# A change to a kernel

A Trainium2 kernel in raw Bass. Each change is traced through the code before it is run; then its result is given, and at the end why.

## The inputs

The reference program's inputs, by name, type and shape:

~~~text
L0_attn_x: float32 [32, 256, 128]
L0_attn_Wkqv: float32 [16, 128, 264]
L0_attn_bkqv: float32 [16, 264]
L0_attn_Wp: float32 [128, 128]
L0_attn_bp: float32 [128]
L0_ffn_gate_w: float32 [16, 128]
L0_ffn_e_bias: float32 [16]
L0_ffn_gate_proj: float32 [16, 64, 128]
L0_ffn_up_proj: float32 [16, 64, 128]
L0_ffn_down_proj: float32 [16, 128, 64]
L0_ffn_shared_gate_w: float32 [64, 128]
L0_ffn_shared_up_w: float32 [64, 128]
L0_ffn_shared_down_w: float32 [128, 64]
L1_attn_wq: float32 [128, 128]
L1_attn_wk: float32 [128, 128]
L1_attn_wv: float32 [128, 128]
L1_attn_wo: float32 [128, 128]
L1_ffn_w1: float32 [128, 512]
L1_ffn_b1: float32 [512]
L1_ffn_w2: float32 [512, 128]
L1_ffn_b2: float32 [128]
~~~

## The kernel

This version passes the check below. Parts that the changes do not touch are left out, as marked.

~~~python
from contextlib import ExitStack
import concourse.bass as bass
from concourse import mybir
ALU = mybir.AluOpType
ACT = mybir.ActivationFunctionType
F32 = mybir.dt.float32
BF16 = mybir.dt.bfloat16
F32R = mybir.dt.float32r
AX_X = mybir.AxisListType.X
P = 128
H = 16
DH = P // H
N = 256
TB = N // P
# ... lines 15 to 25 left out
CHUNK = 512
TC = CHUNK // P
# ... lines 28 to 35 left out
def after(engine, semaphore, count):
    if isinstance(count, int) and count <= 0:
        return
    engine.wait_ge(semaphore, count)
# ... lines 40 to 52 left out
def load_and_fold(nc, io, keep, tiles):
    with ExitStack() as stack:
# ... lines 55 to 72 left out
        bank = [m.ps(f"prep{i}", [P, 512]) for i in range(8)]
# ... lines 74 to 77 left out
        x_in = [m.sem(f"x_in{half}") for half in range(2)]
        ones_set, rounded = m.sem("ones_set"), m.sem("rounded")
        split, hi_done = m.sem("fold_split"), m.sem("weights_rounded")
# ... lines 81 to 124 left out
        with nc.Block() as block:
            @block.sync
            def _(sp):
                sp.dma_start(keep.ident, io["consts"][:, C_IDENT:C_IDENT + P]).then_inc(ident_in, 16)
# ... lines 129 to 215 left out
            def _(act):
# ... lines 217 to 220 left out
                for n, (kind, parts, cols, items, dst) in enumerate(jobs):
# ... lines 222 to 226 left out
                    if kind == ROUND:
                        src = src.rearrange("p (a b) -> p a b", a=dst[0].shape[1])
                        nc.scalar.copy(dst[0], src).then_inc(hi_done, 1)
# ... lines 230 to 234 left out
                    else:
                        src = src.rearrange("p (a b) -> p a b", a=dst.shape[1])
                        nc.scalar.copy(dst, src).then_inc(read_by_act, 1)
# ... lines 238 to 241 left out
            def _(dve):
# ... lines 243 to 255 left out
                for n, (kind, parts, cols, items, dst) in enumerate(jobs):
# ... lines 257 to 267 left out
                    if kind == ROUND:
                        hi, lo = dst
                        his += 1
                        dve.wait_ge(hi_done, his)
# ... lines 272 to 303 left out
def causal_attention(nc, keep, batches):
    pairs = batches // 2
    PT = 2 * TB
# ... lines 307 to 315 left out
    with ExitStack() as stack:
        m = Names(nc, stack)
        xh = m.sb("xh0", [P, PT, P])
        xTs = m.sb("xTs0", [P, W2])
# ... lines 320 to 338 left out
        o_ps = m.ps("o_ps0", [P, 512])
        misc = m.ps("misc0", [P, 512])
        set_up, cleared, stats_done = m.sem("set_up"), m.sem("cleared"), m.sem("stats_done1")
        v_cleared, var_done, mv_kept = m.sem("v_cleared0"), m.sem("var_done1"), m.sem("mv_kept1")
        xh_done, xh_turned, xTs_done = m.sem("xh_done"), m.sem("xh_turned"), m.sem("xTs_done")
# ... lines 344 to 348 left out
        o_copied, o_turned, rec_done, attn_done = m.sem("o_copied"), m.sem("o_turned"), m.sem("rec_done"), m.sem("attn_done")
        attn_turned, attnT_done, proj_ready, res_done = m.sem("attn_turned"), m.sem("attnT_done"), m.sem("proj_ready"), m.sem("res_done")
# ... lines 351 to 361 left out
        def pe_turn_x(pe, p):
            pe.wait_ge(xh_done, (p + 1) * PT)
            after(pe, res_done, p - 1)
            for t in range(PT):
                last = nc.tensor.transpose(misc[:, t * P:(t + 1) * P], xh[:, t, :], keep.ident)
            last.then_inc(xh_turned, 1)
# ... lines 368 to 424 left out
        def pe_turn_back(pe, p, t, makes):
            pe.wait_ge(o_copied, (p + 1) * GROUPS)
# ... lines 427 to 443 left out
        def act_xT(act, p):
            act.wait_ge(xh_turned, p + 1)
            after(act, v_ready, p)
            after(act, x_split, p)
            nc.scalar.copy(xTs[:, :], misc[:, :]).then_inc(xTs_done, 1)
# ... lines 449 to 453 left out
        def act_fold(act, p, h):
            act.wait_ge(g_ready, p * H + h + 1)
            after(act, g_split, p * H + h - 1)
            nc.scalar.copy(g_all[:, h % 2, :], g_ps[:, :]).then_inc(g_taken, 1)
        def act_exp(act, p, s):
# ... lines 459 to 461 left out
            for q in range(4 if kind == 0 else 2):
                at = slice(q, q + 1) if kind == 0 else slice(2 * q, 2 * q + 2)
# ... lines 464 to 467 left out
        def act_attnT(act, p):
            act.wait_ge(attn_turned, p + 1)
            after(act, proj_ready, p)
            nc.scalar.copy(attnT[:, :], misc[:, :]).then_inc(attnT_done, 1)
# ... lines 472 to 474 left out
        def pool_split_x(pool, p, i):
            pool.wait_ge(xTs_done, p + 1)
            after(pool, s_ready, (p - 1) * SLOTS)
            pool_round(x_hi[:, i, :], xTs[:, :]).then_inc(x_rounded, 1)
            pool.wait_ge(x_rounded, p + 1)
            pool.wait_ge(v_ready, p + 1)
            nc.gpsimd.tensor_tensor(x_lo[:, i, :], xTs[:, :], x_hi[:, i, :], ALU.subtract).then_inc(x_split, 1)
# ... lines 482 to 524 left out
        def dve_copy_o(dve, p, g):
            dve.wait_ge(pv_done, (p * GROUPS + g + 1) * 2)
            after(dve, o_turned, p * PT)
            nc.vector.tensor_copy(o[:, :, g, :], o_ps[:, :].rearrange("p (a n) -> p a n", a=2)).then_inc(o_copied, 1)
# ... lines 529 to 537 left out
        def dve_residual(dve, p):
# ... lines 539 to 541 left out
            nc.vector.tensor_tensor(xs, misc[:, :].rearrange("p (t d) -> p t d", t=PT), xs, ALU.add
                                    ).then_inc(res_done, 1)
# ... lines 544 to 562 left out
        END = pairs - 1
        with nc.Block() as block:
# ... lines 565 to 631 left out
            def _(pool):
                nc.gpsimd.memset(xh[:, :, P - 1:P], 1.0).then_inc(set_up, 1)
# ... lines 634 to 651 left out
            def _(dve):
# ... lines 653 to 655 left out
                def body(p, i, first, last):
                    for s in range(SLOTS):
                        if not first and s == PROJECT_AT + 1:
                            dve.wait_ge(res_done, p)
# ... lines 660 to 690 left out
                dve.wait_ge(res_done, pairs)
# ... lines 692 to 710 left out
def moe(nc, keep, tiles):
# ... lines 712 to 716 left out
    RING, LAG, PIECE, XRING = 3, 2, 2, 4
# ... lines 718 to 729 left out
    with ExitStack() as stack:
        m = Names(nc, stack)
        xh = m.sb("xh1", [P, 2, TC, P])
        xTs = m.sb("xTs1", [P, XRING, CHUNK])
# ... lines 734 to 763 left out
        misc = m.ps("misc1", [P, 512])
        y_ps = m.ps("y_ps", [P, 512])
        xh_done, xh_turned, xTs_done = m.sem("xh_done1"), m.sem("xh_turned1"), m.sem("xTs_done1")
# ... lines 767 to 773 left out
        down_done, res_done, stats_done = m.sem("down_done"), m.sem("res_done2"), m.sem("stats_done2")
        var_done, ahead_done = m.sem("var_done2"), m.sem("ahead_done")
        def pe_turn_x(pe, c):
            if c == 1:
                pe.wait_ge(ahead_done, TC)
            else:
                pe.wait_ge(xh_done, TC if c == 0 else c * TC)
                after(pe, l_copied, c)
            if c >= 4:
                pe.wait_ge(wT_done, c // 2)
            into = y_ps if c == 1 else misc
            for t in range(TC):
                last = nc.tensor.transpose(into[:, t * P:(t + 1) * P], xh[:, c % 2, t, :], keep.ident)
            last.then_inc(xh_turned, 1)
# ... lines 788 to 823 left out
        def act_xT(act, c):
            act.wait_ge(xh_turned, c + 1)
            after(act, x_split, c - XRING + 1)
            after(act, l_ready, c - XRING + 1)
            nc.scalar.copy(xTs[:, c % XRING, :], misc[:, :]).then_inc(xTs_done, 1)
        def act_logits(act, c):
            act.wait_ge(l_ready, c + 1)
            after(act, scored, c // 2 - 2)
            nc.scalar.copy(logits[:, c // 2 % 2, c % 2 * TC:(c % 2 + 1) * TC, :],
                           misc[:, 0:TC * E].rearrange("p (t e) -> p t e", t=TC)).then_inc(l_copied, 1)
# ... lines 834 to 841 left out
        def act_wT(act, r):
            act.wait_ge(w_turned, r + 1)
            after(act, w_written, 16 * r)
            nc.scalar.copy(wT[:, :], misc[0:2 * E, :]).then_inc(wT_done, 1)
        def act_round_x(act, c):
            wait_turned_copy(act, c)
            after(act, g_ready, (c - 1) * BLOCKS)
            nc.scalar.copy(x_hi[:, c % 2, :], xTs[:, c % XRING, :]).then_inc(x_rounded, 1)
# ... lines 850 to 853 left out
        def dve_route(dve, r, part):
# ... lines 855 to 868 left out
            if part == 0:
# ... lines 870 to 875 left out
                half = choice[:, :, :].rearrange("p t (q a) -> p (t q) a", a=2)
# ... lines 877 to 910 left out
            else:
# ... lines 912 to 914 left out
                for i in range(2):
                    at = slice(i * TC, (i + 1) * TC)
# ... lines 917 to 921 left out
        def dve_ahead(dve):
# ... lines 923 to 926 left out
            dve.wait_ge(xh_turned, 2)
            nc.vector.tensor_copy(xTs[:, 1, :], y_ps[:, :]).then_inc(ahead_done, 1)
        def dve_residual(dve, c):
            dve.wait_ge(down_done, (c + 1) * BLOCKS)
            xs = keep.x[:, c * TC:(c + 1) * TC, :]
            nc.vector.tensor_tensor(xs, y_ps[:, :].rearrange("p (t d) -> p t d", t=TC), xs, ALU.add).then_inc(res_done, 1)
        def dve_stats(dve, c):
            dve.wait_ge(res_done, c + 1)
# ... lines 935 to 940 left out
        with nc.Block() as block:
# ... lines 942 to 976 left out
            def _(act):
# ... lines 978 to 989 left out
                for n in range(LAST):
# ... lines 991 to 994 left out
                    if n - 1 in turn_x_at:
                        act_xT(act, turn_x_at[n - 1])
# ... lines 997 to 1075 left out
def hyperbolic_attention_and_mlp(nc, io, keep, y_dram, batches):
    GROUP = 4
    GROUPS = H // GROUP
    HP = H // 2
    PITCH = 64
    DROWS = 3 * DH + 4
    IROW, IROWS = 32, 6
    NORM_Q, NORM_K = 3 * DH, 3 * DH + 2
    W2 = 2 * N
    RING = 12
    TURN = 3
    PRODUCTS = (0, 1, 2, 3, 4, 5, 6)
    SUMS_BEHIND = {5: (0,), 6: (2, 4)}
    ROWS_BY_SCALAR = (0, 3)
    EARLY_ROWS = 5
    VALUES_AT = (2, 3, 4, 5)
# ... lines 1092 to 1098 stand in the diff
        m = Names(nc, stack)
        xh = m.sb("xh3", [P, TB, P])
        xTs = m.sb("xTs3", [P, 2, N])
        sq = m.sb("sq", [P, TB, 2 * P])
        sides = m.sb("sides", [P, TB, 2, H])
        signs = m.sb("signs", [P, 2, TB, 2, H])
        rows = m.sb("rows", [P, 2, TB, H, PITCH], F32R)
        rowsT = m.sb("rowsT", [P, RING, 2, N], F32R)
        u = m.sb("u", [P, RING, 2 * W2])
        spare = m.sb("spare", [P, HP, 2 * W2])
        v = m.sb("v3", [P, TURN, TB, H, ROWS])
        o = m.sb("o3", [P, TURN, GROUPS, N])
        rec = m.sb("rec3", [P, TB, H])
        attn = m.sb("attn3", [P, TB, P])
        attnT = m.sb("attnT3", [P, N])
        part_stats = m.sb("part_stats3", [P, TURN, TB, 6])
        part_mv = m.sb("part_mv3", [P, TURN, TB, 2])
        eps = m.sb("eps4", [P, 1])
        std4 = m.sb("std4", [P, TURN, TB])
        rstd4 = m.sb("rstd4", [P, TURN, TB])
        xh4 = m.sb("xh4", [P, TURN, TB, P])
        hidden = m.sb("hidden", [P, WB, N])
# ... lines 1121 to 1128 left out
        o_ps = m.ps("o_ps3", [P, 512])
        r_ps = [m.ps(f"r_ps{n}", [P, 512]) for n in range(2)]
        misc = m.ps("misc3", [P, 512])
        spread = lambda at, n, form, **by: r_ps[1][:, at:at + n].rearrange(form, **by)
# ... lines 1133 to 1137 left out
        S_ = m.sem
        zeroed, v_cleared, stats_done = S_("zeroed"), S_("v_cleared"), S_("stats_done3")
        var_done = S_("var_done3")
        xh_done, xh_turned, xT_done, qkv_ready = S_("xh_done3"), S_("xh_turned3"), S_("xT_done3"), S_("qkv_ready")
        hi_done, qkv_taken = S_("hi_done"), S_("qkv_taken")
        norm2_done, gap_done = S_("norm2_done"), S_("gap_done")
        sides_done, inverse_done, masked_done, far_done = S_("sides_done"), S_("inverse_done"), S_("masked_done"), S_("far_done")
        inv_hi_done, rows_done, rows_turned, rowsT_done = S_("inv_hi_done"), S_("rows_done"), S_("rows_turned"), [S_(f"rowsT_done{n}") for n in range(2)]
        pair_ready, dist_done, u_done = S_("pair_ready"), S_("dist_done"), S_("u_done")
        raised = S_("raised")
        prod_done, root_done, ln_done, w_done, pv_done = S_("prod_done"), S_("root_done"), S_("ln_done"), S_("w_done"), S_("pv_done3")
        sum_landed = [S_(f"sum_landed{n}") for n in range(HP // 2)]
        o_copied, o_turned, rec_done, attn_done = S_("o_copied3"), S_("o_turned3"), S_("rec_done3"), S_("attn_done3")
# ... lines 1151 to 1157 stand in the diff
            after(engine, sum_landed[p // 2], 16 * (b + 1))
        def slot(i, p):
            return (i * HP + p) % RING
        def next_pair(b, p, one_after):
            if p + 1 < HP:
                return b, p + 1
# ... lines 1164 to 1170 stand in the diff
                last = nc.tensor.transpose(misc[:, j * P:(j + 1) * P], xh[:, j, :], keep.ident)
# ... lines 1172 to 1177 stand in the diff
                             stop=True).then_inc(qkv_ready, 1)
        def pe_turn_rows(pe, b, p):
            if p == 0:
                pe.wait_ge(rows_done, b + 1)
                after(pe, relu_done, 2 * (b - 4) - 1)
            after(pe, rowsT_done[p % 2], b * (HP // 2) + p // 2)
            for side in range(2):
                for j in range(TB):
                    at = (side * TB + j) * P
                    src = rows[:, side, j, 2 * p:2 * p + 2, :].rearrange("p h f -> p (h f)").bitcast(F32)
                    last = nc.tensor.transpose(r_ps[p % 2][:, at:at + P], src, keep.ident)
            last.then_inc(rows_turned, 1)
        def pe_pairs(pe, b, p, i):
            pe.wait_ge(rowsT_done[p % 2], b * (HP // 2) + p // 2 + 1)
            after(pe, dist_done, b * HP + p)
            after(pe, u_done, b * HP + p)
            for j in range(TB):
                for ps, r0, n in ((d_ps, 0, DROWS), (i_ps, IROW, IROWS)):
                    for e in range(2):
                        at = slice(e * PITCH + r0, e * PITCH + r0 + n)
                        last = nc.tensor.matmul(ps[:, e * W2 + j * N:e * W2 + (j + 1) * N],
                                                rowsT[at, slot(i, p), 1, j * P:(j + 1) * P],
                                                rowsT[at, slot(i, p), 0, :],
                                                start=True, stop=True)
            last.then_inc(pair_ready, 1)
        def pe_values(pe, b, g, i):
            pe.wait_ge(w_done, b * HP + 2 * g + 2)
            if g == 0:
                pe.wait_ge(qkv_taken, (b + 1) * TB)
            if g % 2 == 0:
                after(pe, o_copied, b * 2 + g // 2)
            if g == 0:
                after(pe, y_done, b - 3)
            for j in range(TB):
                for q in range(GROUP):
                    out = o_ps[q * ROWS:(q + 1) * ROWS, (g % 2) * N:(g % 2 + 1) * N]
                    at = q % 2 * W2 + j * N
                    last = nc.tensor.matmul(out, v[:, i, j, g * GROUP + q, :],
                                            u[:, slot(i, 2 * g + q // 2), at:at + N],
                                            start=(j == 0), stop=(j == TB - 1), skip_group_check=True)
            last.then_inc(pv_done, 1)
        def pe_turn_o(pe, b, j, i, users):
            pe.wait_ge(o_copied, (b + 1) * 2)
            pe.wait_ge(hi_done, users * TB)
            pe.wait_ge(qkv_taken, users * TB)
            after(pe, attn_done, b * TB + j)
            for g in range(GROUPS):
                last = nc.tensor.transpose(misc[:, g * P:(g + 1) * P], o[:, i, g, j * P:(j + 1) * P], keep.ident)
            last.then_inc(o_turned, 1)
        def pe_turn_attn(pe, b):
            pe.wait_ge(attn_done, (b + 1) * TB)
            for j in range(TB):
                last = nc.tensor.transpose(misc[:, j * P:(j + 1) * P], attn[:, j, :], keep.ident)
            last.then_inc(attn_turned, 1)
        def pe_project(pe, b):
            pe.wait_ge(attnT_done, b + 1)
            for j in range(TB):
# ... lines 1235 to 1240 stand in the diff
                                 skip_group_check=True)
        def pe_fold_w1(pe):
            pe.wait_ge(weights_in, 16 * 5)
            nc.tensor.matmul(o_ps[:, :], zsum[:, :], w1_rows[:, :], start=True, stop=False)
            nc.tensor.matmul(o_ps[:, :], last_row[:, :], b1_row[:, :], start=False, stop=True).then_inc(w1_ready, 1)
        def pe_turn_x4(pe, b, i, to, into):
            pe.wait_ge(xh4_done, (b + 1) * TB)
            for j in range(TB):
                last = nc.tensor.transpose(to[:, into + j * P:into + (j + 1) * P], xh4[:, i, j, :], keep.ident)
            last.then_inc(x4_turned, 1)
# ... lines 1251 to 1256 stand in the diff
                w = half * HW + n
                last = nc.tensor.matmul(r_ps[half][:, n * N:(n + 1) * N], w1[:, w * P:(w + 1) * P], xTs[:, 1, :], start=True,
                                        stop=True)
            last.then_inc(h_ready, 1)
        def pe_y(pe, b, copies):
            pe.wait_ge(o_copied, copies)
            pe.wait_ge(relu_done, 2 * (b + 1))
            after(pe, y_done, b)
            for j in range(TB):
                out = o_ps[:, N + j * P:N + (j + 1) * P]
                for w in range(WB):
                    last = nc.tensor.matmul(out, hidden[:, w, j * P:(j + 1) * P], w2[:, w, :], start=(j == 0 and w == 0),
                                            stop=(w == WB - 1), skip_group_check=True)
            last.then_inc(y_ready, 1)
        def act_norm(act, b):
            after(act, xh_turned, b)
            for j in range(TB):
                t = b * TB + j
                nc.scalar.activation(xh[:, j, :], keep.x[:, t, :], ACT.Identity, bias=keep.shift_col(t),
                                     scale=keep.rstd_col(t)).then_inc(xh_done, 1)
        def act_xT(act, b):
# ... lines 1278 to 1289 stand in the diff
            after(act, norm2_done, b)
            by_head = lambda n: misc[:, n * P:(n + 1) * P].rearrange("p (h e) -> p h e", h=H)
            twice = lambda n: by_head(n).unsqueeze(2).to_broadcast([P, H, 2, DH])
            first = rows[:, 0, j, :, 0:2 * DH].rearrange("p h (n e) -> p h n e", n=2)
# ... lines 1294 to 1296 left out
            nc.scalar.activation(sq[:, j, :], misc[:, 0:2 * P], ACT.Square).then_inc(hi_done, 1)
        def copy_rows(engine, b, p, i):
            engine.wait_ge(rows_turned, b * HP + p + 1)
            after(engine, pair_ready, b * HP + p - RING + 1)
            dst = rowsT[:, slot(i, p), :, :].rearrange("p s n -> p (s n)")
            src = r_ps[p % 2][:, :]
            ins = nc.scalar.copy(dst, src) if engine is nc.scalar else nc.vector.tensor_copy(dst, src)
            ins.then_inc(rowsT_done[p % 2], 1)
        def act_roots(act, b, p, i):
# ... lines 1306 to 1309 left out
            else:
                act.wait_ge(u_done, b * HP + p + 1)
# ... lines 1312 to 1315 left out
        def act_weights(act, b, p, i, logarithm):
# ... lines 1317 to 1321 left out
            else:
                act.wait_ge(ln_done, b * HP + p + 1)
                nc.scalar.activation(pair, pair, ACT.Exp, scale=-1.0 if whole else -2.0).then_inc(w_done, 1)
        def act_attnT(act, b):
            act.wait_ge(attn_turned, b + 1)
            after(act, proj_ready, b)
            nc.scalar.copy(attnT[:, :], misc[:, 0:N]).then_inc(attnT_done, 1)
        def act_fold_w1(act):
            act.wait_ge(w1_ready, 1)
            act.wait_ge(rows_set, 2)
            nc.scalar.copy(w1[:, :], o_ps[:, :]).then_inc(w1_folded, 1)
# ... lines 1333 to 1342 stand in the diff
            dst = hidden[:, half * HW:(half + 1) * HW, :].rearrange("p w n -> p (w n)")
            nc.scalar.activation(dst, r_ps[half][:, :], ACT.Relu).then_inc(relu_done, 1)
        def pool_sum(pool, b, p, i):
            pool.wait_ge(root_done, b * HP + p + 2)
            at = slot(i, p)
            nc.gpsimd.dma_start(u[:, at:at + 2, :], spare[:, p:p + 2, :], accum_op=ALU.add).then_inc(sum_landed[p // 2], 16)
        def pool_product(pool, b, p, i):
            pool.wait_ge(u_done, b * HP + p + 1)
# ... lines 1351 to 1356 left out
        def pool_norm(pool, b):
            pool.wait_ge(xh_turned, b)
            for j in range(TB):
                t = b * TB + j
                nc.gpsimd.tensor_scalar(xh[:, j, :], keep.x[:, t, :], keep.rstd_col(t), keep.shift_col(t),
                                        ALU.mult, ALU.add).then_inc(xh_done, 1)
        def pool_norm4(pool, b, i):
            pool.wait_ge(rstd4_done, b + 1)
            after(pool, x4_turned, b - TURN + 1)
            for j in range(TB):
                nc.gpsimd.tensor_scalar(xh4[:, i, j, 0:P - 1], keep.x[:, b * TB + j, 0:P - 1], part_mv[:, i, j, 0:1],
                                        rstd4[:, i, j:j + 1], ALU.subtract, ALU.mult).then_inc(xh4_done, 1)
            pool.wait_ge(xh4_done, (b + 1) * TB)
            xs = keep.x[:, b * TB:(b + 1) * TB, :]
            nc.gpsimd.tensor_tensor(xs, xs, keep.biases[:, R_B2:R_B2 + P].unsqueeze(1).to_broadcast([P, TB, P]), ALU.add
                                    ).then_inc(b2_added, 1)
        def dve_lo(dve, b, j, i):
            vec = nc.vector
            dve.wait_ge(hi_done, b * TB + j + 1)
            after(dve, pv_done, (b - TURN + 1) * GROUPS)
            by_head = lambda n: misc[:, n * P:(n + 1) * P].rearrange("p (h e) -> p h e", h=H)
# ... lines 1378 to 1380 left out
            vec.tensor_copy(v[:, i, j, :, 0:DH], by_head(2)).then_inc(qkv_taken, 1)
        def dve_features(dve, b):
            vec = nc.vector
            vec.tensor_reduce(r_ps[1][:, 0:64],
# ... lines 1385 to 1396 left out
            for side, at in ((0, NORM_Q), (1, NORM_K)):
                vec.scalar_tensor_tensor(out=rows[:, side, :, :, at + 1], in0=norm2[:, :, side, :], scalar=2.0,
                                         in1=rows[:, side, :, :, at], op0=ALU.mult, op1=ALU.subtract)
            dve.wait_ge(sides_done, 3 * (b + 1))
            vec.reciprocal(whole, sides[:, :, :, :]).then_inc(inverse_done, 1)
        def dve_features_end(dve, b):
# ... lines 1403 to 1411 left out
            at = lambda side, n: rows[:, side, :, :, IROW + n:IROW + n + 4:3]
            near = inverse[:, :, :, 0, :].rearrange("p a t h -> p t h a")
            there = far[:, :, :, :].rearrange("p a t h -> p t h a")
            vec.tensor_copy(at(0, 0), near)
            vec.tensor_copy(at(0, 1), near)
            dve.wait_ge(far_done, b + 1)
            vec.tensor_copy(at(1, 0), there)
            vec.tensor_copy(at(1, 2), there).then_inc(inv_hi_done, 1)
            dve.wait_ge(inv_hi_done, b + 1)
            vec.tensor_tensor(at(0, 2), near, at(0, 0), ALU.subtract)
            vec.tensor_tensor(at(1, 1), there, at(1, 0), ALU.subtract).then_inc(rows_done, 1)
        def dve_distances(dve, b, p, i):
            dve.wait_ge(pair_ready, b * HP + p + 1)
            after(dve, pv_done, b * GROUPS + p // 2 - RING // 2 + 1)
            nc.vector.tensor_scalar(u[:, slot(i, p), :], d_ps[:, :], 0.0, None, ALU.max).then_inc(dist_done, 1)
        def dve_ratio(dve, b, p, i):
            dve.wait_ge(dist_done, b * HP + p + 1)
            nc.vector.scalar_tensor_tensor(out=u[:, slot(i, p), :], in0=i_ps[:, :], scalar=1.0 / DEN_MIN,
                                           in1=u[:, slot(i, p), :], op0=ALU.min, op1=ALU.mult).then_inc(u_done, 1)
        def dve_copy_o(dve, b, n, i):
            dve.wait_ge(pv_done, b * GROUPS + 2 * n + 2)
            after(dve, o_turned, (b - TURN + 1) * TB)
            nc.vector.tensor_copy(o[:, i, 2 * n:2 * n + 2, :], o_ps[:, :].rearrange("p (g n) -> p g n", g=2)
                                  ).then_inc(o_copied, 1)
        def dve_normalise(dve, b, j):
            dve.wait_ge(o_turned, b * TB + j + 1)
            ov = misc[:, :].rearrange("p (h r) -> p h r", h=H)
# ... lines 1439 to 1444 left out
        def dve_residual(dve, b):
            dve.wait_ge(proj_ready, b + 1)
            xs = keep.x[:, bass.ds(b * TB, TB), :]
            nc.vector.tensor_tensor(xs, misc[:, N:2 * N].rearrange("p (t d) -> p t d", t=TB), xs, ALU.add
                                    ).then_inc(res_done, 1)
# ... lines 1450 to 1458 left out
        def dve_y(dve, b):
# ... lines 1460 to 1462 left out
            nc.vector.tensor_tensor(xs, o_ps[:, N:2 * N].rearrange("p (t d) -> p t d", t=TB), xs, ALU.add
                                    ).then_inc(y_done, 1)
        def over_batches(engine, body):
            def turn(r, some):
                for i in range(some):
                    b = TURN * r + i
# ... lines 1469 to 1472 left out
            whole = batches // TURN
            for r in range(2):
                turn(r, TURN)
            with engine.Fori(2, whole) as r:
                turn(r, TURN)
            turn(whole, batches % TURN)
        def written_out(body):
            for b in range(batches):
                body(b, b % TURN, b >= 1, b >= 2, b >= 3, b >= 4, b >= 5, b + 1 < batches, b + 2 < batches)
        END = batches - 1
        with nc.Block() as block:
            @block.tensor
            def _(pe):
                pe_turn_x(pe, 0)
                for j in range(TB):
                    pe_qkv(pe, 0, j)
# ... lines 1489 to 1506 stand in the diff
                            pe_turn_rows(pe, b, r)
                        if four_before and p == HIDDEN_AT[1]:
                            pe_hidden(pe, b - 4, 1, (b + 1) * (HP // 2))
                        if one_before and p in VALUES_AT:
                            pe_keep_busy(BUSY_AHEAD.get(p, 0))
                            pe_values(pe, b - 1, VALUES_AT.index(p), (i - 1) % TURN)
                        if one_after:
# ... lines 1514 to 1517 left out
                        if two_before:
                            if BACK_AT <= p < BACK_AT + TB:
                                pe_turn_o(pe, b - 2, p - BACK_AT, (i - 2) % TURN, b + 2 if one_after else batches)
                            if p == ATTN_AT:
                                pe_turn_attn(pe, b - 2)
                            if p == PROJECT_AT:
                                pe_project(pe, b - 2)
# ... lines 1525 to 1546 stand in the diff
                    after(pe, rowsT_done[0], batches * (HP // 2))
                    after(pe, relu_done, 2 * b)
                    pe_turn_x4(pe, b, b % TURN, r_ps[0], 0)
                copies = 2 * batches
                pe_y(pe, END - 4, copies - 2)
# ... lines 1552 to 1559 left out
                for g in range(GROUPS):
                    pe_values(pe, END, g, END % TURN)
                after(pe, res_done, END)
# ... lines 1563 to 1576 left out
            def _(act):
                act_norm(act, 0)
                act_xT(act, 0)
# ... lines 1580 to 1589 left out
                        act_relu(act, relu_of, 1)
                    for n in range(2):
                        act_weights(act, b, p + n, i, False)
                def body(b, i, one_before, two_before, three_before, four_before, five_before, one_after, two_after):
                    copy_rows(act, b, ROWS_BY_SCALAR[1], i)
# ... lines 1595 to 1606 stand in the diff
                        if one_after and p in (0, 2):
                            act_hi(act, b + 1, p // 2)
                        if four_before and p == 2:
                            act_relu(act, b - 4, 0)
                    if three_before:
                        act_std4(act, b - 3, i)
                    for p in range(HP):
                        act_roots(act, b, p, i)
                        if two_before and p == 5:
                            act_attnT(act, b - 2)
                        if one_after and p == 4:
# ... lines 1618 to 1624 stand in the diff
                        for half in range(2):
                            act_relu(act, END - 3, half)
                        act_attnT(act, END - 1)
# ... lines 1628 to 1642 stand in the diff
            def _(pool):
                nc.gpsimd.memset(rows[:, :, :, :, :].bitcast(F32), 0.0).then_inc(v_cleared, 1)
                nc.gpsimd.memset(v[:, :, :, :, DH:ROWS], 0.0).then_inc(v_cleared, 1)
                pool.wait_ge(v_cleared, 2)
                nc.gpsimd.memset(rows[:, 0, :, :, NORM_K:NORM_K + 2].bitcast(F32), 1.0).then_inc(zeroed, 1)
# ... lines 1648 to 1652 left out
                def body(b, i, one_before, two_before, three_before, four_before, five_before, one_after, two_after):
                    for p in PRODUCTS:
                        pool_product(pool, b, p, i)
                        if p == 0 and one_before:
# ... lines 1657 to 1666 stand in the diff
                    pool_norm4(pool, b, b % TURN)
                for p in range(0, HP, 2):
                    wait_sum(pool, END, p)
            @block.vector
            def _(dve):
# ... lines 1672 to 1679 left out
                def body(b, i, one_before, two_before, three_before, four_before, five_before, one_after, two_after):
                    for p in range(HP):
                        if p == 3 and three_before:
                            dve.wait_ge(res_done, b - 2)
                        if p == 4 and three_before:
# ... lines 1685 to 1690 stand in the diff
                        if p == 2 and five_before:
                            dve_y(dve, b - 5)
                        if p == 3 and three_before:
                            dve_stats(b - 3, i)
                        if p == 4 and three_before:
                            dve_aggregate(b - 3, i)
                        if p == 6 and three_before:
                            dve_rstd4(dve, b - 3, i)
                        if one_before and p == 4:
                            dve_copy_o(dve, b - 1, 0, (i - 1) % TURN)
                        if one_after:
                            if p in (2, 4):
                                dve_lo(dve, b + 1, p // 2 - 1, (i + 1) % TURN)
                            if p == FEATURES_AT:
                                after(dve, relu_done, 2 * (b - 3))
# ... lines 1706 to 1709 left out
                        if one_before and p == 6:
                            dve_copy_o(dve, b - 1, 1, (i - 1) % TURN)
                        if one_after and p == 7:
                            for r in (1, 2):
                                copy_rows(dve, b + 1, r, (i + 1) % TURN)
                        following = next_pair(b, p, one_after)
                        if following:
                            dve_distances(dve, *following, i if p + 1 < HP else (i + 1) % TURN)
                over_batches(dve, body)
                last = lambda b: b % TURN
                def dve_moments(b):
                    dve.wait_ge(res_done, b + 1)
# ... lines 1722 to 1757 left out
class Kept:
    def __init__(self, m, tiles):
# ... lines 1760 to 1764 left out
        self.ident_f = m.sb("ident", [P, P])
        self.ident = self.ident_f[:, :]
        self.biases = m.sb("biases", [P, R_WIDTH])
        self.qkvoT = m.sb("qkvoT", [P, 4, P])
    def first_block(self, m):
        self.mask = m.sb("mask", [P, N])
# ... lines 1771 to 1785 left out
        keep = Kept(Names(nc, stack), tiles)
# ... lines 1787 to 1835 left out
~~~

## The check

Each version is built for the chip and then run in the instruction-level simulator with its race detector on. The run must end, and the outputs must be finite and agree with the reference within bounds. A version can fail by a data race, a semaphore race, a deadlock, NaN or inf, wrong values, a read of memory that it has not written, or a refusal by the build. The simulator fills memory that was never written with NaN and refuses most reads of bytes that still belong to an earlier tile.

## Change 1, to the kernel above

~~~diff
--- before.py
+++ after.py
@@ -1092,7 +1092,8 @@
     BACK_AT, ATTN_AT, PROJECT_AT = 4, 6, 7
     HIDDEN_AT = (1, 3)
     FEATURES_AT = 5
-    BUSY_AHEAD, BUSY_BEHIND = {5: 1}, {4: 4, 7: 1}
+    BUSY_BESIDE = {5: 5}
+    BUSY_AHEAD, BUSY_BEHIND = {5: 1}, {4: 4}
     HW = WB // 2
     NORM_BEHIND, NORM4_BEHIND = 2, 6
     with ExitStack() as stack:
@@ -1151,7 +1152,7 @@
         attn_turned, attnT_done, proj_ready, res_done = S_("attn_turned3"), S_("attnT_done3"), S_("proj_ready3"), S_("res_done3")
         weights_in, w1_ready, w1_folded, rows_set = S_("weights_in4"), S_("w1_ready"), S_("w1_folded"), S_("rows_set4")
         std4_done, rstd4_done, xh4_done, x4_turned = S_("std4_done"), S_("rstd4_done"), S_("xh4_done"), S_("x4_turned")
-        late_xT4_done, h_ready, relu_done = S_("late_xT4_done"), S_("h_ready"), S_("relu_done")
+        xT4_done, h_ready, relu_done = S_("xT4_done"), S_("h_ready"), S_("relu_done")
         b2_added = S_("b2_added")
         y_ready, y_done, y_stored = S_("y_ready"), S_("y_done"), S_("y_stored")
         def wait_sum(engine, b, p):
@@ -1164,7 +1165,6 @@
             return (b + 1, 0) if one_after else None
         def pe_turn_x(pe, b):
             pe.wait_ge(xh_done, (b + 1) * TB)
-            after(pe, res_done, b - 3)
             after(pe, hi_done, b * TB)
             after(pe, qkv_taken, b * TB)
             for j in range(TB):
@@ -1172,6 +1172,8 @@
             last.then_inc(xh_turned, 1)
         def pe_qkv(pe, b, j):
             pe.wait_ge(xT_done, b + 1)
+            if j == 0:
+                after(pe, res_done, b - 3)
             after(pe, hi_done, b * TB + j)
             after(pe, qkv_taken, b * TB + j)
             nc.tensor.matmul(misc[:, 0:3 * P], xTs[:, 0, j * P:(j + 1) * P], keep.qkvoT[:, 0:3, :], start=True,
@@ -1235,6 +1237,12 @@
                 last = nc.tensor.matmul(misc[:, N + j * P:N + (j + 1) * P], attnT[:, j * P:(j + 1) * P],
                                         keep.qkvoT[:, 3, :], start=True, stop=True)
             last.then_inc(proj_ready, 1)
+        def pe_keep_busy_beside(pe, b, count):
+            after(pe, relu_done, 2 * (b - 4) + 1)
+            after(pe, rowsT_done[0], (b + 1) * (HP // 2))
+            for n in range(count):
+                nc.tensor.matmul(r_ps[0][:, 0:N], keep.ident, keep.qkvoT[:, 0:2, :], start=True, stop=True,
+                                 skip_group_check=True)
         def pe_keep_busy(count):
             for n in range(count):
                 nc.tensor.matmul(o_ps[:, N:2 * N], keep.ident, keep.qkvoT[:, 0:2, :], start=True, stop=True,
@@ -1251,6 +1259,7 @@
         def pe_hidden(pe, b, half, rows_read):
             if half == 0:
                 pe.wait_ge(w1_folded, 1)
+                pe.wait_ge(xT4_done, b + 1)
             pe.wait_ge(rowsT_done[half], rows_read)
             after(pe, relu_done, 2 * b - 1 + half)
             for n in range(HW):
@@ -1278,12 +1287,6 @@
             act.wait_ge(xh_turned, b + 1)
             after(act, qkv_ready, b * TB)
             nc.scalar.copy(xTs[:, 0, :], misc[:, 0:N]).then_inc(xT_done, 1)
-        def act_both_xT(act, b, b4):
-            act.wait_ge(xh_turned, b + 1)
-            act.wait_ge(x4_turned, b4 + 1)
-            after(act, qkv_ready, b * TB)
-            after(act, h_ready, 2 * b4)
-            nc.scalar.copy(xTs[:, :, :].rearrange("p s n -> p (s n)"), misc[:, :]).then_inc(xT_done, 1)
         def act_hi(act, b, j):
             act.wait_ge(qkv_ready, b * TB + j + 1)
             after(act, rows_turned, b * HP)
@@ -1333,10 +1336,10 @@
         def act_std4(act, b, i):
             act.wait_ge(var_done, (b + 1) * TB)
             nc.scalar.activation(std4[:, i, :], part_mv[:, i, :, 1], ACT.Sqrt, bias=eps[:, 0:1]).then_inc(std4_done, 1)
-        def act_late_xT4(act, b, at):
+        def act_xT4(act, b, at):
             act.wait_ge(x4_turned, b + 1)
             after(act, h_ready, 2 * b)
-            nc.scalar.copy(xTs[:, 1, :], at).then_inc(late_xT4_done, 1)
+            nc.scalar.copy(xTs[:, 1, :], at).then_inc(xT4_done, 1)
         def act_relu(act, b, half):
             act.wait_ge(h_ready, 2 * b + half + 1)
             after(act, y_ready, b)
@@ -1489,18 +1492,13 @@
                 for p in range(EARLY_ROWS):
                     pe_turn_rows(pe, 0, p)
                 pe_pairs(pe, 0, 0, 0)
+                pe_turn_x(pe, 1)
                 pe_fold_w1(pe)
                 def body(b, i, one_before, two_before, three_before, four_before, five_before, one_after, two_after):
                     for p in range(HP):
                         following = next_pair(b, p, one_after)
                         if following:
                             pe_pairs(pe, *following, i if p + 1 < HP else (i + 1) % TURN)
-                        if one_after and p == 0:
-                            pe_turn_x(pe, b + 1)
-                        if four_before and p == 0:
-                            if not one_after:
-                                pe.wait_ge(res_done, b - 2)
-                            pe_turn_x4(pe, b - 4, (i - 4) % TURN, misc, N)
                         if one_after and p == 1:
                             pe_qkv(pe, b + 1, 0)
                         for r in {0: (5, 6), 1: (7,)}.get(p, ()):
@@ -1525,22 +1523,27 @@
                         if one_after:
                             for r in {6: (1,), 7: (4,)}.get(p, ()):
                                 pe_turn_rows(pe, b + 1, r)
+                        if p == HP - 1:
+                            if two_after:
+                                pe_turn_x(pe, b + 2)
+                            if three_before and one_after:
+                                pe.wait_ge(o_copied, 2 * b)
+                                pe_turn_x4(pe, b - 3, i, o_ps, 0)
                         if one_before:
-                            if p == HP - 1:
-                                pe.wait_ge(o_copied, 2 * b)
                             pe_keep_busy(BUSY_BEHIND.get(p, 0))
+                        if four_before and one_after and p in BUSY_BESIDE:
+                            pe_keep_busy_beside(pe, b, BUSY_BESIDE[p])
+                        if four_before and p == 0:
+                            pe.wait_ge(xT4_done, b - 3)
                         if five_before and p == 0:
                             pe_y(pe, b - 5, 2 * (b - 1))
                         if four_before and p == HIDDEN_AT[0]:
-                            if not one_after:
-                                pe.wait_ge(late_xT4_done, 1)
                             pe_hidden(pe, b - 4, 0, (b + 1) * (HP // 2))
                 over_batches(pe, body)
                 after(pe, res_done, END - 1)
                 def turn_o(b, j):
                     pe_turn_o(pe, b, j, b % TURN, batches)
                 def hidden_of(b):
-                    pe.wait_ge(late_xT4_done, b - END + 5)
                     for half in range(2):
                         pe_hidden(pe, b, half, batches * (HP // 2))
                 def turn_x4(b):
@@ -1595,12 +1598,9 @@
                     if one_before:
                         nc.scalar.preload_act_table_set("natural_log_exp_and_others")
                     if one_after:
-                        if four_before:
-                            act_both_xT(act, b + 1, b - 4)
-                        else:
-                            act_xT(act, b + 1)
-                    elif four_before:
-                        act_late_xT4(act, b - 4, misc[:, N:2 * N])
+                        act_xT(act, b + 1)
+                    if four_before:
+                        act_xT4(act, b - 4, o_ps[:, 0:N])
                     for p in range(0, HP, 2):
                         if one_before:
                             weights(b - 1, (i - 1) % TURN, p, b - 4 if four_before and p == 4 else None)
@@ -1618,7 +1618,7 @@
                             copy_rows(act, b + 1, ROWS_BY_SCALAR[0], (i + 1) % TURN)
                 over_batches(act, body)
                 nc.scalar.preload_act_table_set("natural_log_exp_and_others")
-                act_late_xT4(act, END - 3, r_ps[0][:, 0:N])
+                act_xT4(act, END - 3, r_ps[0][:, 0:N])
                 for p in range(0, HP, 2):
                     weights(END, END % TURN, p)
                     if p == 0:
@@ -1628,15 +1628,15 @@
                 nc.scalar.preload_act_table_set("sqrt_and_others")
                 for b in (END - 2, END - 1):
                     act_std4(act, b, b % TURN)
-                act_late_xT4(act, END - 2, r_ps[0][:, 0:N])
+                act_xT4(act, END - 2, r_ps[0][:, 0:N])
                 act_attnT(act, END)
                 for half in range(2):
                     act_relu(act, END - 2, half)
-                act_late_xT4(act, END - 1, r_ps[0][:, 0:N])
+                act_xT4(act, END - 1, r_ps[0][:, 0:N])
                 for half in range(2):
                     act_relu(act, END - 1, half)
                 act_std4(act, END, END % TURN)
-                act_late_xT4(act, END, r_ps[0][:, 0:N])
+                act_xT4(act, END, r_ps[0][:, 0:N])
                 for half in range(2):
                     act_relu(act, END, half)
             @block.gpsimd
@@ -1657,10 +1657,10 @@
                             pool_sum(pool, b - 1, HP - 2, (i - 1) % TURN)
                         if p == NORM_BEHIND and two_after:
                             pool_norm(pool, b + 2)
+                        if p == NORM4_BEHIND and three_before:
+                            pool_norm4(pool, b - 3, i)
                         for n in SUMS_BEHIND.get(p, ()):
                             pool_sum(pool, b, n, i)
-                        if p == NORM4_BEHIND and three_before:
-                            pool_norm4(pool, b - 3, i)
                 written_out(body)
                 pool_sum(pool, END, HP - 2, END % TURN)
                 for b in (END - 2, END - 1, END):
@@ -1685,6 +1685,8 @@
                             dve.wait_ge(stats_done, (b - 2) * TB)
                         dve_ratio(dve, b, p, i)
                         if p == 0 and three_before:
+                            if one_after:
+                                dve.wait_ge(xh_turned, b + 2)
                             dve_residual(dve, b - 3)
                         for r in {0: (4,), 1: (5, 6), 2: (7,)}.get(p, ()):
                             copy_rows(dve, b, r, i)
~~~

### Trace

**Step 1. The diff, hunk by hunk.**
- Constants: `BUSY_BEHIND` loses entry 7; `BUSY_BESIDE = {5: 5}` is new.
- `late_xT4_done` becomes `xT4_done`.
- `pe_turn_x` drops its `res_done` wait; `pe_qkv` takes it at `j == 0` (bank `misc`).
- `pe_keep_busy_beside` writes `r_ps[0][:, 0:N]`.
- `pe_hidden` half 0 waits `xT4_done`.
- `act_both_xT` is removed; `act_late_xT4` becomes `act_xT4`.
- PE body: `pe_turn_x(1)` goes into the preamble. `pe_turn_x(b+2)`, and `pe_turn_x4(b-3)` into `o_ps[0:N]`, move to `p == HP-1`. The `o_copied` wait moves with them, and `xT4_done` is awaited at p 0.
- ACT body: `act_xT(b+1)`, then `act_xT4(b-4, o_ps)`. Tail calls are renamed.
- Pool: `pool_norm4` runs before the sums at p 6.
- DVE: `wait_ge(xh_turned, b + 2)` before `dve_residual(b-3)`.

**Step 2. Is `misc` still held for the residual?** `pe_project(b-2)` writes `misc[:, 256:512]` at p 7 of body b, and `pe_turn_x(b+2)` then writes `misc[:, 0:256]` in the same bank. `dve_residual(b-2)` runs in body b+1 and now waits `xh_turned >= b+3`. That count is reached when turn_x(b+2) completes, so the DVE read cannot overlap the PE write. The next PE write is `pe_qkv(b+2, 0)`, with `res_done >= b-1`, which is the residual of b-2. It also waits `xT_done >= b+3`, so ACT has read columns 0:256. With b = 5: residual 3 waits for 8 turns, and qkv 7 waits `res_done` 4. Both PE edges close.

**Step 3. ACT and DVE reads of `misc`.** After `xh_turned` reaches b+2, `act_xT(b+1)` reads columns 0:256 and `dve_residual(b-3)` reads 256:512 of one bank. Nothing printed orders the two. Formerly turn_x waited on `res_done`, so they were ordered. The Trainium skill's PSUM page says a ScalarE read and a VectorE read of one bank and quadrant collide on the chip. The bytes are disjoint and neither is a write, so no value depends on the order in the simulator. Whether the detector counts two reads as a bank conflict is not shown. This stays open as the main risk.

**Step 4. Other accesses before turn_x(b+2).** `act_attnT(b-2)` reads `misc[0:N]`; `pe_project(b-2)` waits `attnT_done` and comes earlier on PE. `dve_normalise` is closed by `attn_done` in `pe_turn_attn`. The qkv(b+1) readers are closed by `hi_done >= (b+2)*TB` and the same count of `qkv_taken`.

**Step 5. `xh` single buffer.** `pool_norm(b+2)` in body b waits `xh_turned >= b+2`, meaning turn_x(b+1) from body b-1 has read `xh`. Turn_x(b+2) then waits `xh_done >= (b+3)*TB`. In the preamble, turn_x(1) needs `xh_done` 4. The normalisation of batch 1 is in omitted lines; body 0 of Pool normalises batch 2, so batch 1 is presumably normalised before the bodies. Its order against `act_fold_w1` cannot be read.

**Step 6. The last body and the removed wait.** In body END, `if not one_after: pe.wait_ge(res_done, b - 2)` is gone. The next PE write of `misc` there is `pe_turn_o(END-2)` at p 4. Before it, `pe_pairs(END, 5)` waits `u_done >= END*8+5`, which comes from `dve_ratio(4)`. DVE has already passed `dve.wait_ge(res_done, b - 2)` at p 3. The residual of END-3 is therefore complete. In END the new DVE wait is skipped, correctly, since END-1 has no turn_x.

**Step 7. `o_ps` as the place for x4.** In body b, `pe_turn_x4(b-3)` waits `o_copied >= 2*b`, so both copies of batch b-1 have left. Y of b-5 in columns 256:512 was read already, because `pe_values(b-1, 0)` waits `y_done >= b-4`. The next PE write is `pe_y(b-4)` at p 0 of body b+1, behind `xT4_done >= b-2`, which is the copy of b-3. Keep-busy at p 7 is now zero, so nothing intervenes. Body 3 is the first turn and body 4 the first wait (`xT4_done` 1), under `four_before` alone. Both ends match.

**Step 8. Counts and slots.** Slot `i` for batch b-3 is right since TURN is 3. END-1 turns END-4; the tail starts at END-3, read from `r_ps[0]`. `xT4_done` reaches b+1 after batch b in bodies and tail alike, so the wait in `pe_hidden` counts correctly. `xTs[:, 1]` is protected by `h_ready >= 2*b`.

**Step 9. Keep-busy beside.** It writes `r_ps[0]` at p 5 after `relu_done >= 2(b-4)+1`, relu half 0, and `rowsT_done[0] >= (b+1)*4`, all even rows of b. A `pe_turn_rows(b+1, 0)` issued earlier than this would be lost; that line is omitted, but the row needs `rows_done` after the features of p 5, so p 6 or later is likely. The operands have the shapes of the existing `pe_keep_busy`: 256 columns, one bank.

**Step 10. Is there a cycle at p 7?** PE waits on `pool_norm4(b-3)`, which needs `rstd4_done` from DVE p 6, which needs `act_std4`, issued before the roots. DVE p 6 needs `pv_done` of PE p 5. Pool now reaches norm4 before the sums 2 and 4, so their `root_done` does not delay it; sum 0 needs only roots 0 and 1. ACT's `act_attnT` needs PE p 6. The xh4 slot wait is three batches old. DVE's new wait needs turn_x(b+1) of body b-1, issued before turn_x4 there. At p 0, `xT4_done` needs ACT past `copy_rows(b, 3)`, whose turn comes from the preceding PE work. No cycle appears.

**Step 11. `two_after` inside `over_batches`.** PE now depends on this flag in the register loop. Lines 1469 to 1472 are omitted; the flag is in the signature already, yet its value in the last loop turn cannot be checked.

**Step 12. Weighing.** No certain fault was found. The riskiest new write is turn_x4 into `o_ps`, closed by `pe.wait_ge(o_copied, 2 * b)` and `pe.wait_ge(xT4_done, b - 3)`. Remaining risks, in order: the ACT/DVE same-bank reads as a reported race, then the hidden flag or preamble order as a deadlock. The forecast is a pass with moderate confidence.

Verdict before the run: it passes the check (chance of passing: 64 in 100).

### Result

The version failed with a data race.

~~~text
PsumBankConflict: PSUM bank conflict (core 0): DVE READ(misc3) and the earlier Activation READ(misc3) both use PSUM bank 7, partitions 0-31, and nothing orders them: the earlier instruction is Activation instruction #1855 and engine DVE is only synchronized with Activation instructions through #1850.
Prior Instruction I-15195 : ACT TensorCopy wait:S[qkv_ready]>=8 out=[dt.float32@xTs3_set:[[512, 128], [1, 256]]] in=[dt.float32@misc3_set:[[512, 128], [1, 256]]]  update:S[xT_done3]++1
Current Instruction I-18125 : DVE TensorTensor wait:S[proj_ready3]>=1 out=[dt.float32@x_set:[[8192, 128], [1, 256]]] in=[dt.float32@misc3_set+256:[[512, 128], [1, 256]], dt.float32@x_set:[[8192, 128], [1, 256]]] op=AluOpType.add  update:S[res_done3]++1
~~~

## Trying a fix

Step 3 found this: `qkv_ready` 8 puts `act_xT(4)` in body 3; `proj_ready3` 1 marks `dve_residual(0)`. DVE is synchronized only through Activation #1850, the read is #1855. The added `xh_turned` wait set it off; `xT_done`, raised by that read, supplies the missing order.

~~~diff
--- before.py
+++ after.py
@@ -1687,5 +1687,5 @@
                         if p == 0 and three_before:
                             if one_after:
-                                dve.wait_ge(xh_turned, b + 2)
+                                dve.wait_ge(xT_done, b + 2)
                             dve_residual(dve, b - 3)
                         for r in {0: (4,), 1: (5, 6), 2: (7,)}.get(p, ()):
~~~

`xT_done` at b+2 means ACT has finished `act_xT(b+1)`, which itself waited for the turn, so both the PE write and the ACT read precede the residual. ACT gets there on DVE work of earlier bodies only, so no cycle shows. The next increment waits behind `res_done` through the projection. Left over: later bodies, where the keep-busy writes to `r_ps[0]` and a left-out `pe_turn_rows` call may show a second fault. Chance of passing: 82 in 100.

The patched version passed the check.

The run confirms that waiting on `xT_done` removes the reported pair and that no second fault showed; the patched version was not run on a chip. The patch cures the fault: the residual starts once the ACT copy has ended. It gives up any overlap of these two reads, which the bank forbids, and keeps every other part of the change. `after(act, res_done, b - 3)` in `act_xT` would be another place, which was not run. The try says that the added `xh_turned` wait set the fault off. That is not so: the fault came from taking the `res_done` wait out of `pe_turn_x`, and the added wait orders the residual after the PE write but not against the ACT read. That no cycle arises also rests on left-out lines, among them those that turn rows 0, 2 and 3 for the next batch; the run bears it out.

## Why change 1 failed

The rule comes from the message, and the Trainium skill's PSUM page states it too: two engines may not touch one PSUM bank and quadrant with nothing ordering them, reads against reads included. In the passing kernel `after(pe, res_done, b - 3)` stood in `pe_turn_x`, ahead of the ACT copy, so the residual came before the turn and the turn before the copy. Moved to `pe_qkv`, it comes too late to order the copy, and `xh_turned` releases both readers. Where the two reads overlap in time on a chip, the page measures `PSUM_COLLISION` and wrong read data.

The trace in hindsight. Step 3 went wrong in its weighing, not its search. It named the exact pair, saw that both are freed by `xh_turned`, and saw that the old wait had ordered them. It then held that "no value depends on the order in the simulator" and that the detector's view of two reads "is not shown".

The printed check indeed does not name bank conflicts, but the PSUM page, which the step itself cited, says that ScalarE-read with VectorE-read raises the error even on disjoint columns of a bank, and that colliding reads mostly return wrong data. Disjoint columns and the absence of a write were therefore no defence.

Step 12 then ranked this above the other risks and still forecast a pass. Step 10 is loose: `dve_rstd4` precedes the second `dve_copy_o` at p 6, so it follows only the first copy, whose values PE issues by p 3. That does not alter its result. The trace named no second definite fault, and the patched version showed none.

To carry over. When a wait moves from the producer of a PSUM bank to a later instruction, list every pair of engines that it ordered on the same quadrant of that bank, two readers of disjoint columns included. Two waits on the same increment do not order the two waiters.
